# Head-minor layout for the rotated query and key splits, with the DRAM scratch stored once per split and the six-block stacks assembled on load

A Trainium2 kernel in raw Bass, reviewed for correctness before it was run.

## The reference

~~~python
import numpy as np
import jax
import jax.numpy as jnp
def _softmax(x, axis=-1):
    return jax.nn.softmax(x, axis=axis)
def _gelu(x):
    return jax.nn.gelu(x, approximate=True)
def _silu(x):
    return jax.nn.silu(x)
def _sigmoid(x):
    return jax.nn.sigmoid(x)
def _layernorm(x, axis=-1, eps=1e-05):
    m = jnp.mean(x, axis=axis, keepdims=True)
    v = jnp.var(x, axis=axis, keepdims=True)
    return (x - m) / jnp.sqrt(v + eps)
def _scatter_add(tgt, idx, src, axis=0):
    return tgt.at[idx].add(src)
def _segment_sum(src, seg, n):
    return jax.ops.segment_sum(src, seg, n)
kernel_name = 'mk_seq_postln_d1_jaxref_r4_957358'
def setup_inputs(seed: int=0):
    np.random.seed(seed)
    _w = jnp.asarray
    def _L0_attn_setup():
        import jax, jax.numpy as jnp
        import numpy as np
        N_HEAD = 16
        def _rope_cos_sin(T, D):
            half = D // 2
            i = jnp.arange(half, dtype=jnp.float32)
            alpha = 1.0 / 10000.0 ** (2.0 * i / D)
            ang = jnp.arange(T, dtype=jnp.float32)[:, None] * alpha
            return (jnp.cos(ang), jnp.sin(ang))
        def _apply_rope(t, cos, sin):
            half = t.shape[-1] // 2
            xr, xi = (t[..., :half], t[..., half:])
            return jnp.concatenate([xr * cos - xi * sin, xr * sin + xi * cos], axis=-1)
        key = jax.random.key(seed)
        ks = jax.random.split(key, 5)
        B, T, C = (4, 512, 256)
        s = 0.02
        x = jax.random.normal(ks[0], (B, T, C), jnp.float32)
        wq = jax.random.normal(ks[1], (C, C), jnp.float32) * s
        wk = jax.random.normal(ks[2], (C, C), jnp.float32) * s
        wv = jax.random.normal(ks[3], (C, C), jnp.float32) * s
        wp = jax.random.normal(ks[4], (C, C), jnp.float32) * s
        zb = jnp.zeros((C,), jnp.float32)
        return {'x': x, 'wq': wq, 'bq': zb, 'wk': wk, 'bk': zb, 'wv': wv, 'bv': zb, 'wp': wp, 'bp': zb}
    _L0_attn_in = _L0_attn_setup()
    def _L0_ffn_setup():
        import jax, jax.numpy as jnp
        import numpy as np
        TOP_K = 8
        NUM_EXPERTS = 32
        HIDDEN = 256
        EXPERT_DIM = 128
        key = jax.random.key(seed)
        k1, k2, k3, k4 = jax.random.split(key, 4)
        hidden_states = jax.random.normal(k1, (1, 512, HIDDEN), dtype=jnp.float32)
        gate_w = jax.random.normal(k2, (NUM_EXPERTS, HIDDEN), dtype=jnp.float32) * 0.02
        gate_up_w = jax.random.normal(k3, (NUM_EXPERTS, 2 * EXPERT_DIM, HIDDEN), dtype=jnp.float32) * 0.02
        down_w = jax.random.normal(k4, (NUM_EXPERTS, HIDDEN, EXPERT_DIM), dtype=jnp.float32) * 0.02
        return {'hidden_states': hidden_states, 'gate_w': gate_w, 'gate_up_w': gate_up_w, 'down_w': down_w}
    _L0_ffn_in = _L0_ffn_setup()
    _d = {'L0_attn_x': _L0_attn_in['x'], 'L0_attn_wq': _L0_attn_in['wq'], 'L0_attn_bq': _L0_attn_in['bq'], 'L0_attn_wk': _L0_attn_in['wk'], 'L0_attn_bk': _L0_attn_in['bk'], 'L0_attn_wv': _L0_attn_in['wv'], 'L0_attn_bv': _L0_attn_in['bv'], 'L0_attn_wp': _L0_attn_in['wp'], 'L0_attn_bp': _L0_attn_in['bp'], 'L0_ffn_gate_w': _L0_ffn_in['gate_w'], 'L0_ffn_gate_up_w': _L0_ffn_in['gate_up_w'], 'L0_ffn_down_w': _L0_ffn_in['down_w']}
    _x0 = _d['L0_attn_x']
    _d['L0_attn_x'] = jax.random.normal(jax.random.fold_in(jax.random.key(seed), 1), (16, 512, 256), dtype=_x0.dtype)
    del _x0
    return _d
def reference(L0_attn_x, L0_attn_wq, L0_attn_bq, L0_attn_wk, L0_attn_bk, L0_attn_wv, L0_attn_bv, L0_attn_wp, L0_attn_bp, L0_ffn_gate_w, L0_ffn_gate_up_w, L0_ffn_down_w):
    def _L0_attn_ref(x, wq, bq, wk, bk, wv, bv, wp, bp):
        import jax, jax.numpy as jnp
        import numpy as np
        N_HEAD = 16
        def _rope_cos_sin(T, D):
            half = D // 2
            i = jnp.arange(half, dtype=jnp.float32)
            alpha = 1.0 / 10000.0 ** (2.0 * i / D)
            ang = jnp.arange(T, dtype=jnp.float32)[:, None] * alpha
            return (jnp.cos(ang), jnp.sin(ang))
        def _apply_rope(t, cos, sin):
            half = t.shape[-1] // 2
            xr, xi = (t[..., :half], t[..., half:])
            return jnp.concatenate([xr * cos - xi * sin, xr * sin + xi * cos], axis=-1)
        B, T, C = x.shape
        H = N_HEAD
        D = C // H
        def heads(w, b):
            return (x @ w.T + b).reshape(B, T, H, D).transpose(0, 2, 1, 3)
        q, k, v = (heads(wq, bq), heads(wk, bk), heads(wv, bv))
        cos, sin = _rope_cos_sin(T, D)
        q = _apply_rope(q, cos, sin)
        k = _apply_rope(k, cos, sin)
        scale = 1.0 / np.sqrt(D).astype(np.float32)
        att = jnp.einsum('bhtd,bhsd->bhts', q, k) * scale
        causal = jnp.tril(jnp.ones((T, T), bool))
        att = jnp.where(causal, att, jnp.float32(-jnp.inf))
        att = jax.nn.softmax(att, axis=-1)
        y = jnp.einsum('bhts,bhsd->bhtd', att, v)
        y = y.transpose(0, 2, 1, 3).reshape(B, T, C)
        return y @ wp.T + bp
    def _L0_ffn_ref(hidden_states, gate_w, gate_up_w, down_w):
        import jax, jax.numpy as jnp
        import numpy as np
        TOP_K = 8
        NUM_EXPERTS = 32
        HIDDEN = 256
        EXPERT_DIM = 128
        B, S, H = hidden_states.shape
        x = hidden_states.reshape(-1, H)
        logits = x @ gate_w.T
        probs = jax.nn.softmax(logits.astype(jnp.float32), axis=-1)
        top_w, top_idx = jax.lax.top_k(probs, TOP_K)
        top_w = top_w / jnp.sum(top_w, axis=-1, keepdims=True)
        top_w = top_w.astype(x.dtype)
        comb = jnp.sum(jax.nn.one_hot(top_idx, NUM_EXPERTS, dtype=x.dtype) * top_w[..., None], axis=1)
        def body(acc, ws):
            guw, dw, w_e = ws
            gu = x @ guw.T
            g, u = jnp.split(gu, 2, axis=-1)
            y = u * jax.nn.silu(g) @ dw.T
            return (acc + y * w_e[:, None], None)
        init = jnp.zeros_like(x)
        out, _ = jax.lax.scan(body, init, (gate_up_w, down_w, comb.T))
        return out.reshape(B, S, H)
    x = L0_attn_x
    x = _layernorm(x + _L0_attn_ref(x, L0_attn_wq, L0_attn_bq, L0_attn_wk, L0_attn_bk, L0_attn_wv, L0_attn_bv, L0_attn_wp, L0_attn_bp), axis=-1)
    x = _layernorm(x + _L0_ffn_ref(x, L0_ffn_gate_w, L0_ffn_gate_up_w, L0_ffn_down_w), axis=-1)
    return x
_drawn_inputs = setup_inputs
def setup_inputs(seed=0):
    import zlib
    import numpy as np
    out = dict(_drawn_inputs(seed))
    spreads = {'L0_attn_bq': (0.0, 0.8),
     'L0_attn_bk': (0.0, 0.8),
     'L0_attn_bv': (0.0, 0.1),
     'L0_attn_bp': (0.0, 0.1)}
    factors = {'L0_attn_wq': 8.0,
     'L0_attn_wk': 8.0,
     'L0_attn_wv': 4.666,
     'L0_ffn_gate_w': 8.0,
     'L0_ffn_gate_up_w': 8.0,
     'L0_ffn_down_w': 8.0}
    for name, (base, spread) in spreads.items():
        noise = np.random.default_rng([zlib.crc32(name.encode()), seed]).standard_normal(out[name].shape)
        drawn = base * np.exp(spread * noise) if base else spread * noise
        out[name] = jnp.asarray(drawn.astype(out[name].dtype))
    for name, factor in factors.items():
        out[name] = (out[name] * factor).astype(out[name].dtype)
    return out
~~~

## The kernel before

This version passed the check below.

Parts that the change does not touch are left out, as marked.

~~~python
from contextlib import ExitStack
import numpy as np
import concourse.bass as bass
import concourse.mybir as mybir
F32 = mybir.dt.float32
BF16 = mybir.dt.bfloat16
F16 = mybir.dt.float16
I32 = mybir.dt.int32
I16 = mybir.dt.int16
ALU = mybir.AluOpType
ACT = mybir.ActivationFunctionType
AX = mybir.AxisListType
P = 128
B, T, C = 16, 512, 256
H, D = 16, 16
E, F, TOPK = 32, 128, 8
NT = T // P
NC = C // P
NQ = H // 4
HALF = D // 2
EPS = 1e-5
NEG = -1e30
KS = 6 * D
KX = KS + 3
DV = D + 1
VW = NT * H * DV + D
MUNITS = [(3, h, 1) for h in range(4)] + [(2, h, 1) for h in range(4)] + [(1, 0, 2), (1, 2, 2), (0, 0, 4)]
NM = len(MUNITS)
SUNITS = [(0, h, 1) for h in range(4)] + [(1, h, 1) for h in range(4)] + [(2, 0, 2), (2, 2, 2), (3, 0, 4)]
NU = len(SUNITS)
UNIT_OF = {(s, h): u for u, (s, h0, nh) in enumerate(SUNITS) for h in range(h0, h0 + nh)}
LAST_UNIT = [max(u for u, unit in enumerate(SUNITS) if unit[0] == s) for s in range(NT)]
SLOT_X = (0, 1)
SLOT_Q = (2, 3)
SLOT_V = (5, 7)
SLOT_K = (6, 7)
SLOT_X_OUT = (0, 1)
SLOT_ROPE_Q = (2, 3)
SLOT_ROPE_K = (6, 7)
SLOT_VALUES = (5, 6)
SLOT_ROTATE = (3, 7)
SLOT_FIRST = (4, 9)
SLOT_REST = (4, 9)
SLOT_SECOND = (5, 10)
SLOT_LAST = (5, 11)
SLOT_WRITE = (7, 12)
SLOT_DEN = 2
SLOT_RECIP = 4
SLOT_REC_OUT = 6
SLOT_REC_IN = 10
SLOT_NUM = 9
SLOT_DIVIDE = 12
SLOT_PROJECT = (15, 16)
SLOT_ADD = (15, 16)
SLOT_STATS = (16, 17)
SLOT_RSQRT = 20
SLOT_MEAN = 20
SLOT_NORM = 22
SLOT_STORE = 21
SLOT_X1 = (24, 25)
SLOT_X1_OUT = (24, 25)
SLOT_SPLIT = 26
SLOT_LOWER = 29
SLOT_ROUTER = 26
SLOT_ROUTER_IN = 26
SLOT_CHOICE = (26, 27)
SLOT_MASK = 27
SLOT_RANK = 28
SLOT_RANK_IN = 28
SLOT_EXP = 28
SLOT_RESIDUAL = 0
SCATTER_STEPS = 20
SLOT_WEIGHTS = 31
SLOT_TABLE = 10
SLOT_TABLE_OUT = 25
SLOT_TAILS = 27
STEPS = 32
LE = STEPS // NQ
PLACES = [(4, 0), (5, 1), (6, 0), (6, 2), (7, 0), (7, 1), (7, 2), (0, 1), (1, 0), (1, 1), (1, 2)]
MSLOT = {at: m for m, at in enumerate(PLACES)}
MHALF = 4
SPLIT, TURN, TURN_OUT, ROWS_K = (1, 2), (3, 2), 3, 4
PREP_K = 2
BLK, UNIT = 256, 128
GROUPS = ((0, 7), (7, 13), (13, 16))
NG = len(GROUPS)
GMAX = max(hi - lo for lo, hi in GROUPS)
RS = [(hi - lo) * T + UNIT for lo, hi in GROUPS]
NROW = [E * rs + BLK for rs in RS]
YROWS = GMAX * T * TOPK
DUMP = 32767
MB = GMAX * T // UNIT
NBW = E * MB // 2
NPAIR = [(hi - lo) * T * TOPK // BLK - E // 2 for lo, hi in GROUPS]
NSINGLE = 2 * E
NSLOT = [n // 2 + NSINGLE // 4 for n in NPAIR]
SLOT0 = [sum(NSLOT[:g]) for g in range(NG + 1)]
S = SLOT0[-1]
LAG = 2
TWO_Y = 2 * STEPS
RW = 2 * C + 3 * E
NXT = 4
NYR = 7
NIDX = 16
NYG = 3
NREG = 8
RT = 11
VT = 7
WT = 6
NTAB = [n + NSINGLE for n in NPAIR]
TAB0 = [sum(NTAB[:g]) for g in range(NG + 1)]
TB = [0]
# ... lines 113 to 126 left out
NPIECE, NLAG = 4, NT + 2
FIRST_TILE, FIRST_LOAD = 9, 6
PIECES_AT = plan()
TILE_SLOT = {q: k for (k, place), work in PIECES_AT.items() for q, j in work if j == NPIECE - 1}
TILES_AT = {k: [q for q in TILE_SLOT if TILE_SLOT[q] == k] for k in set(TILE_SLOT.values())}
FIRST_SUM, NK = min(k for k, place in PIECES_AT), max(k for k, place in PIECES_AT) + 1
# ... lines 133 to 139 left out
LOADS_AT = loads_plan()
DENSE = SLOT0[NG - 1]
LATER = (2 * SLOT0[1] - 20) // 14 * 14
EARLY_HOMES, LATE_HOMES = list(range(14)), list(range(14, 20)) + list(range(10, 14))
HOMES = [EARLY_HOMES[n % 14] if n < LATER else LATE_HOMES[(n - LATER) % 10] for n in range(2 * S)]
NXR = 20
# ... lines 146 to 150 left out
SINGLES = split_slots()
# ... lines 152 to 161 left out
COLUMNS = table_columns()
# ... lines 163 to 169 left out
LATE_SCATTER = 46
LATE_SPLIT, LATE_LOWER, LATE_WEIGHTS = 37, 38, 40
# ... lines 172 to 179 left out
GROUP_OF = [g for g in range(NG) for _ in range(NSLOT[g])]
# ... lines 181 to 250 left out
                    take(i, "dn", p + E * stage - 1)
                if stage == 1 and p in (2, 3):
                    take(i, "fin", p - 2)
    return bank
ODD_BANK = odd_plan()
def odd_bank(*job):
    return ODD_BANK[job]
def build(nc, x, wq, bq, wk, bk, wv, bv, wp, bp, gate_w, gate_up_w, down_w,
          cos_t, sin_t, ident_h, mask_h, route_h, pads_h, out, NB=B):
    parts_dram = nc.dram_tensor("qk_parts", [B, 2, H * KS, T], BF16, kind="Internal").ap()
    att_dram = nc.dram_tensor("attention", [B, H, 2, D, T], F32, kind="Internal").ap()
    x1_dram = nc.dram_tensor("x1_scratch", [B, T, C], F32, kind="Internal").ap()
    rec_dram = nc.dram_tensor("reciprocals", [B, H, T], F32, kind="Internal").ap()
    xsort = [nc.dram_tensor(f"x_sorted{k}", [NROW[k], RW // 2], I32, kind="Internal").ap() for k in range(NG)]
    ytok = [nc.dram_tensor(f"y_tokens{k}", [YROWS, C], I32, kind="Internal").ap() for k in range(NG)]
    with ExitStack() as ctx:
        def sb(name, shape, dt=F32):
            return ctx.enter_context(nc.sbuf_tensor(name, shape, dt))
        def sem(name):
            return ctx.enter_context(nc.semaphore(name))
# ... lines 271 to 305 left out
        qs, ks = (stacks[:, n, :, :, :] for n in range(2))
        vx = sb("vx", [P, 2 * VW])
        pT = [sb("pT0", [P, 4, T]), sb("pT1", [P, 4, T - P])]
        work = sb("work", [P, 3 * T])
        xin = sb("xin", [P, NT, C])
        xTden = sb("xTden", [P, NC, T])
        ynum = sb("ynum", [P, NC, T])
        den = sb("den", [P, H * T // P])
        qf = sb("qf", [P, 2, T])
        pbuf = sb("pbuf", [P, 2, 3, T], BF16)
        yev = sb("yev", [P, T])
        mn = sb("mn", [P, NT, 4])
        mr = sb("mr", [P, NT, 4])
        mp = sb("mp", [P, NT, 3, 4], BF16)
        mrow = sb("mrow", [12, T], BF16)
        x1 = sb("x1", [P, NT, C])
        x1T = sb("x1T", [P, NC, T])
        eq = x1T[:, :, :].rearrange("p a t -> p (a t)")
        nbm = eq[:, 0:NBW].bitcast(BF16).rearrange("p (e m) -> p e m", e=E)
# ... lines 325 to 350 left out
        xhl_w = xhl_words.bitcast(F32).rearrange("p (t c) -> p t c", t=NT)[:, :, C:C + E]
        xhl_dest = xhl_words.bitcast(I16).rearrange("p (t c) -> p t c", t=NT)[:, :, 2 * C + 2 * E:2 * C + 3 * E]
        xhl_rows = xhl_words.bitcast(I32).rearrange("p (t c) -> p t c", t=NT)
        prep = sb("prep", [P, 3 * C + 3 * E + 8])
        mxd, rinvb, rwide = (prep[:, k * C:(k + 1) * C] for k in range(3))
        mm = prep[:, 3 * C:3 * C + E]
        mgu = prep[:, 3 * C + E:3 * C + 3 * E].rearrange("p (e m) -> p e m", e=E)
        mx2 = prep[:, 3 * C + 3 * E:3 * C + 3 * E + 4].rearrange("p (r m) -> p r m", r=2)
        rcp = prep[:, 3 * C + 3 * E + 4:3 * C + 3 * E + 8].rearrange("p (r m) -> p r m", r=2)
        first_parts = pT[1][:, :, :].rearrange("p h t -> p (h t)").bitcast(BF16).rearrange("p (r a t) -> p r a t", r=2, a=3)
        wv_nat, wp_nat = (pT[0][:, k, :].rearrange("p (m c) -> p m c", m=2) for k in range(2))
        gate_nat = pT[1][0:E, 0, 0:C]
        def flat(v):
            return v.rearrange("p a t -> p (a t)")
        row_homes = [(qs.rearrange("p r h t -> p (r h t)"), 5), (ks.rearrange("p r h t -> p (r h t)"), 5),
                     (flat(pT[1][:, :, :]), 2), (pbuf[:, :, :, :].rearrange("p r a t -> p (r a t)"), 2),
                     (flat(xTden[:, :, :]), 1), (flat(ynum[:, :, :]), 1), (flat(qf[:, :, :]), 1), (flat(x1[:, :, :]), 1),
                     (flat(xin[:, :, :]), 1), (spare[:, :], 1)]
        def row_views(dt, width):
            return [home.bitcast(dt)[:, k * 2 * width:(k + 1) * 2 * width].rearrange("p (m c) -> p m c", m=2)
                    for home, count in row_homes for k in range(count)]
        xnat = row_views(F16, RW)
        xw = [v[:, :, C:C + E] for v in row_views(F32, RW // 2)]
        xrows = row_views(I32, RW // 2)
        xdest = [v[:, :, 2 * C + 2 * E:2 * C + 3 * E] for v in row_views(I16, RW)]
# ... lines 376 to 387 left out
        ps = ctx.enter_context(nc.psum_tensor("ps", [P, 8, 512], F32))
        BANK_G, BANK_U, BANK_PV, BANK_X = (0, 1), (2, 3), 7, (4, 5)
# ... lines 390 to 426 left out
        s_os = [sem(f"s_os{k}") for k in range(2 * NT)]
        N_CST = 16 * (2 + 4 + 3 + 2 + 1)
        N_WNAT = 16 * (4 + 3)
        N_SET = 12
        LN = 10
        def rotated(b, n):
            return x1T if (b, n) == (0, 1) else qf
        def parts(b, n):
            return first_parts if (b, n) == (0, 1) else pbuf[:, :, :, :]
        def part_count(b, n, part):
            return 1 + 2 * part + n if b == 0 else 4 * b + 2 * n + part + 1
        def st_bank(m, u):
            return (NU * m + u) % 3
        def wait(eng, s, value):
            if value > 0:
                eng.wait_ge(s, value)
        def has(i, lo, hi):
            return lo <= i <= hi
        def rows_gu(r):
# ... lines 446 to 485 left out
                return self.values[COLUMNS[n][b]]
        block = ctx.enter_context(nc.Block())
        @block.sync
        def _(sp):
            def constants():
                for dst, src in ((cosT[:, :], cos_t), (sinT[:, :], sin_t)):
                    sp.dma_start(dst, src).then_inc(s_cst, 16)
                for dst, src in ((bqc, bq), (bkc, bk)):
                    for r in range(2):
                        sp.dma_start(dst[:, r:r + 1], src.rearrange("(h r j o) -> r h j o", h=H, r=2, o=1)[r]).then_inc(s_cst, 16)
                for kc in range(NC):
                    sp.dma_start(bvc[:, kc:kc + 1], bv.rearrange("(n p o) -> n p o", p=P, o=1)[kc]).then_inc(s_cst, 16)
                sp.dma_start(bias[:, :], bp.rearrange("(o c) -> o c", o=1).to_broadcast([P, C])).then_inc(s_cst, 16)
                sp.dma_start(x1[:, 0, 0:P], mask_h[0]).then_inc(s_cst, 16)
                sp.dma_start(x1[:, 1, 0:P], mask_h[1]).then_inc(s_cst, 16)
                sp.dma_start(route[:, :], route_h).then_inc(s_cst, 16)
            sp.dma_start(ident[:, :], ident_h).then_inc(s_id, 16)
            for n, src in enumerate((wq, wk)):
                for r in range(2):
                    sp.dma_start(x1T[:, n, r * C:(r + 1) * C],
                                 src.rearrange("(h r j) c -> r h j c", h=H, r=2)[r]).then_inc(s_wnat, 16)
            sp.dma_start(wv_nat, wv.rearrange("(m p) c -> p m c", p=P)).then_inc(s_wnat, 16)
            sp.dma_start(wp_nat, wp.rearrange("(m p) c -> p m c", p=P)).then_inc(s_wnat, 16)
            sp.dma_start(gate_nat, gate_w).then_inc(s_wnat, 16)
            constants()
            for e in range(2):
                load_rows(sp, e)
            for g in range(NG):
                sp.dma_start(xsort[g][E * RS[g]:E * RS[g] + UNIT, :].rearrange("(a b) c -> a (b c)", a=16),
                             pads_h.rearrange("(a b) c -> a (b c)", a=16)).then_inc(s_tail, 16)
            def load_stack(m):
                b, g, r = m // NQ, m % NQ, m % 3
                if g == 0:
                    wait(sp, s_qkw, 192 * (b + 1))
                wait(sp, s_st, NU * (m - 2))
                for n, dst in enumerate((qs, ks)):
                    sp.dma_start(dst[0:KS, r, :, :],
                                 parts_dram[b, n, 4 * KS * g:4 * KS * (g + 1), :].rearrange("(h k) t -> k h t", h=4)).then_inc(s_stk[r], 16)
            def max_rows(m):
                wait(sp, s_mr, m + 1)
                sp.dma_start(qs[KS:KX, m % 3, :, :], mrow[:, :]).then_inc(s_md[m % 3], 16)
            def residual_rows(b):
                wait(sp, s_x1t, 2 * b)
                wait(sp, s_x1s, 16 * b)
                wait(sp, s_lo, b)
                sp.dma_start(x1[:, :, :], x[b].rearrange("(n p) c -> p n c", p=P)).then_inc(s_xr, 16)
            def denominators_in(b):
# ... lines 533 to 538 left out
            def reciprocals_in(b):
# ... lines 540 to 543 left out
                for c in range(NC):
                    src = rec_dram[b][8 * c:8 * c + 8, :].rearrange("h (o t) -> h o t", o=1).to_broadcast([8, D, T])
                    sp.dma_start(xTden[:, c, :], src).then_inc(s_yd, 16)
            def numerators_in(b):
                wait(sp, s_rot, 4 * min(b + 3, NB))
                wait(sp, s_prj, 2 * b)
                for c in range(NC):
                    sp.dma_start(ynum[:, c, :], att_dram[b][8 * c:8 * c + 8, 0]).then_inc(s_yd, 16)
            def write_parts(b, n):
                runs = (((0, 3, 0), (3, 2, 0), (5, 1, 0)), ((0, 3, 0), (3, 2, 1), (5, 1, 2)))[n]
                wait(sp, s_pp, 2 * b + n + 1)
                dst = parts_dram[b, n].rearrange("(p r a) t -> r p a t", r=2, a=6)
                for half in range(2):
                    for at, count, part in runs:
                        src = parts(b, n)[:, half, part:part + count, :] if n == 0 else \
                            parts(b, n)[:, half, part:part + 1, :].to_broadcast([P, count, T])
                        sp.dma_start(dst[half][:, at:at + count, :], src).then_inc(s_qkw, 16)
            x_row = Table(sp, 1, [E * rs for rs in RS])
            tail_regs = [sp.alloc_register(f"tail_{k}") for k in range(NREG)]
            def clear_tail(g, e):
                if e == 0:
                    wait(sp, s_tab, g + 1)
                if e % NREG == 0:
                    sp.load(tail_regs, ztab[0:1, g, e:e + NREG])
                row = sp.snap(tail_regs[e % NREG], min_val=0, max_val=NROW[g] - UNIT)
                sp.dma_start(xsort[g][bass.ds(row, UNIT), :].rearrange("(a b) c -> a (b c)", a=16),
                             pads_h.rearrange("(a b) c -> a (b c)", a=16)).then_inc(s_tail, 16)
            def block_in(n):
# ... lines 572 to 590 left out
                if pieces(n) == 1:
                    src = xsort[g][bass.ds(x_row(n, 0), BLK), :].rearrange("(p m) c -> p m c", m=2)
                    sp.dma_start(xrows[HOMES[n]], src).then_inc(s_xs[HOMES[n]], 16)
                    return
                for m in range(2):
                    sp.dma_start(xrows[HOMES[n]][:, m, :], xsort[g][bass.ds(x_row(n, m), UNIT), :]).then_inc(s_xs[HOMES[n]], 16)
            def sum_in(q):
# ... lines 598 to 603 left out
                rows = ytok[g][first * P * TOPK:(first + 1) * P * TOPK, :].rearrange("(p k) c -> p k c", k=TOPK)
                sp.dma_start(yg[:, r, :, :].bitcast(I32), rows).then_inc(s_yg[r], 16)
            def sum_rows(q):
                b, t = q // NT, q % NT
# ... lines 608 to 677 left out
        def _(pool):
# ... lines 679 to 720 left out
            load_x(1)
            nc.gpsimd.memset(ks[KS:KX, :, :, :], 1.0).then_inc(s_ones, 1)
            pool.wait_ge(s_ones, 1)
            nc.gpsimd.memset(vx[:, :], 1.0).then_inc(s_ones, 1)
# ... lines 725 to 750 left out
        def _(pe):
# ... lines 752 to 760 left out
            odd = Odd()
            def xpose4(k, src):
                for n in range(4):
                    last = nc.tensor.transpose(ps[:, k, n * P:(n + 1) * P], src(n), ident[:, :])
                return last
            pe.wait_ge(s_id, 16)
            pe.wait_ge(s_wnat, N_WNAT)
            for n, m in enumerate((0, 1)):
                xpose4(n, lambda k: x1T[:, m, (k % 2) * C + (k // 2) * P:(k % 2) * C + (k // 2) * P + P]).then_inc(s_wT, 1)
# ... lines 770 to 797 left out
            def p1_transpose(b, kc):
                wait(pe, s_xin, 16 * (b + 1))
                k = odd.take(s_xT, 2 * b + kc + 1, "x", b, kc)
                xpose4(k, lambda n: xin[:, n, kc * P:(kc + 1) * P]).then_inc(s_p1t, 1)
            def p1_qk(b, n, half):
                wait(pe, s_xT, 2 * b + 2)
                w = (wqT, wkT)[n]
# ... lines 805 to 813 left out
                    t = 2 * v + m
                    for kc in range(NC):
                        last = mmul(ps[:, k, m * C:(m + 1) * C], xTden[:, kc, t * P:(t + 1) * P], wvT[:, kc, :],
                                    start=(kc == 0), stop=(kc == NC - 1))
                last.then_inc(s_p1v, 1)
            def max_unit(at, m):
                tt, h0, nh = MUNITS[m]
                r, n = at % 3, (tt + 1) * P
                if m == 0:
                    wait(pe, s_stk[r], 32 * (at // 3 + 1))
                k = odd.take(s_red, NM * at + m + 1, "max", at, m)
                for a in range(nh):
                    h = h0 + a
                    mmul(ps[:, k, a * n:(a + 1) * n], qs[0:KS, r, h, tt * P:(tt + 1) * P], ks[0:KS, r, h, 0:n],
                         start=True, stop=False)
                    last = mmul(ps[:, k, a * n + tt * P:(a + 1) * n], identb[:, :], maskq[:, :], start=False, stop=True)
                last.then_inc(s_mx, 1)
            def max_transpose(at):
                wait(pe, s_spl, at + 1)
# ... lines 833 to 1047 left out
        def _(act):
            def actv(o, i, f, **k):
                return nc.scalar.activation(o, i, f, **k)
            for n, dst in enumerate((wqT, wkT, wvT, wpT)):
                act.wait_ge(s_wT, n + 1)
                actv(dst[:, :, :].rearrange("p a b -> p (a b)"), ps[:, n, :], ACT.Copy).then_inc(s_wev, 1)
            act.wait_ge(s_wT, 5)
            actv(gateT[:, :, :].rearrange("p a b -> p (a b)"), ps[:, 4, 0:2 * E], ACT.Copy).then_inc(s_wev, 1)
            def scale_rows(stage, e):
                n = e + E * stage - 1
# ... lines 1058 to 1062 left out
            def prepare(stage, e):
                n = e + E * stage - 1
                if 0 <= n < E:
                    act.wait_ge(s_str, n + 1)
                    actv(gu_hi[:, n].rearrange("p a b f -> p (a b f)"), ps[:, odd_bank("gu", n), :], ACT.Copy).then_inc(s_shi, 1)
                    act.wait_ge(s_dtr, n + 1)
                    act.wait_ge(s_mm, n + 1)
                    actv(products(n, 1)[:, 0, :], ps[:, odd_bank("dn", n), 0:C], ACT.Copy, scale=mm[:, n:n + 1]).then_inc(s_dev, 1)
                    if n >= 2:
                        act.wait_ge(s_dm, n - 1)
                    actv(sizes(n % 2), ps[:, odd_bank("dn", n), 0:C], ACT.Abs, scale=mm[:, n:n + 1]).then_inc(s_dev, 1)
                    if n + 2 < E:
                        load_rows(act, n + 2)
                if stage == 1 and e == 3:
                    act.wait_ge(s_fin, 2)
                    actv(rinvb, ps[:, odd_bank("fin", 1), 0:C], ACT.Copy).then_inc(s_rb, 1)
                n = e - 5
                if stage == 1 and 0 <= n < E // 2:
                    act.wait_ge(s_dsc, n + 1)
                    actv(dn[:, 2 * n:2 * n + 2, 0, :], scaled(n % 2), ACT.Copy).then_inc(s_dhi, 1)
            def x_out(b, kc):
                wait(act, s_p1t, 2 * b + kc + 1)
                actv(xTden[:, kc, :], ps[:, odd_bank("x", b, kc), :], ACT.Copy).then_inc(s_xT, 1)
            def x1_out(b, kc):
                wait(act, s_gt, b)
# ... lines 1088 to 1090 left out
                wait(act, s_x1t, 2 * b + kc + 1)
                actv(x1T[:, kc, :], ps[:, odd_bank("x1", b, kc), :], ACT.Copy).then_inc(s_x1T, 1)
            def router_exp(b):
                wait(act, s_rt, RT * b + RT)
                actv(le[:, :, :], lg[:, :, :], ACT.Exp).then_inc(s_le, 1)
            def max_out(at):
                wait(act, s_mt, at + 1)
                m = at - 1
                if m >= 0:
                    wait(act, s_md[m % 3], 16 * (m // 3 + 1))
                actv(mrow[:, :], ps[0:12, odd_bank("turn", at), :].bitcast(BF16)[:, 0:T], ACT.Copy).then_inc(s_mr, 1)
            def part_copy(b, n, part):
                at = 2 * b + n
                if part == 0:
                    wait(act, s_rot, 2 * at + 2)
                    if b > 0:
                        wait(act, s_qkw, 96 * at)
                else:
                    wait(act, s_rest, at + 1)
                actv(parts(b, n)[:, :, part, :], rotated(b, n)[:, :, :], ACT.Copy).then_inc(s_part, 1)
            def values(b, v):
                wait(act, s_p1v, 2 * b + v + 1)
                at = (b % 2) * VW + 2 * v * H * DV
                dst = vx[:, at:at + 2 * H * DV].rearrange("p (m h d) -> p m h d", m=2, h=H)
                actv(dst[:, :, :, 0:D], ps[:, odd_bank("v", b, v), :].rearrange("p (m h d) -> p m h d", m=2, h=H),
                     ACT.Copy).then_inc(s_vx, 1)
            def ln_norm(b):
                wait(act, s_nb, b + 1)
                for t in range(NT):
                    actv(x1[:, t, :], x1[:, t, :], ACT.Identity, bias=nb[:, t:t + 1], scale=rs[:, t:t + 1]).then_inc(s_x1, 1)
            def exp(i, g, k, a):
                m, s, h = NQ * i + g, k // 2, 2 * (k % 2) + a
# ... lines 1123 to 1128 left out
                actv(pT[s % 2][:, h0:h0 + nh, 0:n], ps[:, st_bank(m, u), 0:nh * n].rearrange("p (a n) -> p a n", a=nh), ACT.Exp,
                     scale=float(1.0 / np.sqrt(np.float32(D)))).then_inc(s_exp, 1)
            def upper_rows(b):
                wait(act, s_x1, NT * (b + 1))
                wait(act, s_scat, 512 * b)
                actv(xhl[:, :, 0:C], x1[:, :, :], ACT.Copy).then_inc(s_hi, 1)
            def attention_out(i, g):
                n = NQ * i + g
                wait(act, s_pv, 4 * (n + 1))
                wait(act, s_yw, 16 * n)
                actv(yev[:, :], ps[:, BANK_PV, :], ACT.Copy).then_inc(s_yv, 1)
            def attention_store(i, g):
                wait(act, s_yv, NQ * i + g + 1)
                act.dma_start(att_dram[i, 4 * g:4 * g + 4].rearrange("h w d t -> (h w d) t"), yev[:, :]).then_inc(s_yw, 16)
            expert = Table(act, 0, [E - 1] * NG)
            def block_copy(n):
# ... lines 1145 to 1148 left out
                wait(act, s_xt, n + 1)
                actv(xT[:, n % NXT, :, :].rearrange("p k t -> p (k t)"), ps[:, BANK_X[n % 2], :].bitcast(F16), ACT.Copy).then_inc(s_xe, 1)
            def tanh(s):
                for a in range(2):
# ... lines 1153 to 1162 left out
            def row_indices(n):
                width = 2 // pieces(n)
                for b in range(pieces(n)):
                    c = 2 * (n % NIDX) + b
                    actv(yidx[:, c:c + width].rearrange("p (m o) -> p m o", o=1),
                         xdest[HOMES[n]][:, b:b + width, bass.ds(expert(n, b), 1)], ACT.Copy).then_inc(s_iy, 1)
                    actv(ywt[:, c:c + width].rearrange("p (m o) -> p m o", o=1),
                         xw[HOMES[n]][:, b:b + width, bass.ds(expert(n, b), 1)], ACT.Copy).then_inc(s_iy, 1)
            def upper(s):
                wait(act, s_t2, s + 1)
                wait(act, s_d, 2 * (s - 1))
                actv(hh[:, s % 2, :], hf[:, s % 2, :], ACT.Copy).then_inc(s_hh, 1)
            def rows_copy(n):
                if y_on_vector(n):
# ... lines 1177 to 1256 left out
        def _(dve):
            V = nc.vector
            dve.wait_ge(s_id, 16)
            dve.wait_ge(s_cst, N_CST)
            V.tensor_copy(identb[:, :], ident[:, :]).then_inc(s_set, 1)
            V.tensor_copy(identh[:, :], ident[:, :]).then_inc(s_set, 1)
# ... lines 1263 to 1270 left out
            for kc in range(NC):
                V.tensor_copy(x1[:, 2 + kc, 0:P], bvc[:, kc:kc + 1].to_broadcast([P, P])).then_inc(s_set, 1)
            dve.wait_ge(s_set, N_SET)
            def measure(stage, e):
                if stage == 0:
                    r = e % 2
                    dve.wait_ge(s_row[r], 16 * (e // 2 + 1))
                    V.tensor_reduce(mx2[:, r, :], rows_gu(r), axis=AX.X, op=ALU.max,
                                    apply_absolute_value=True).then_inc(s_sv, 1)
                    dve.wait_ge(s_sv, 3 * e + 1)
                    V.tensor_scalar_max(mgu[:, e, :], mx2[:, r, :], 1e-15).then_inc(s_sv, 1)
# ... lines 1282 to 1287 left out
            def lower_weights(stage, e):
                n = e + E * stage - 1
                if 0 <= n < E:
                    dve.wait_ge(s_shi, n + 1)
                    V.tensor_tensor(gu_lo[:, n].rearrange("p a b f -> p (a b f)"), ps[:, odd_bank("gu", n), :],
                                    gu_hi[:, n].rearrange("p a b f -> p (a b f)"), ALU.subtract).then_inc(s_slo, 1)
            def prepare(stage, e):
                n = e + E * stage - 1
                if 0 <= n < E:
                    dve.wait_ge(s_dev, 2 * n + 2)
                    if n > 0:
                        dve.wait_ge(s_dm, n)
                    V.tensor_tensor(mxd, sizes(n % 2), mxd if n else sizes(0), ALU.max).then_inc(s_dm, 1)
                if stage == 1 and e == 2:
                    dve.wait_ge(s_fin, 1)
# ... lines 1303 to 1320 left out
                if stage == 1 and 0 <= n < E // 2:
                    dve.wait_ge(s_dhi, n + 1)
                    V.tensor_tensor(dn[:, 2 * n:2 * n + 2, 1, :], scaled(n % 2), dn[:, 2 * n:2 * n + 2, 0, :],
                                    ALU.subtract).then_inc(s_dlo, 1)
            def rope(b, n, half):
                if b > 0:
                    wait(dve, s_pp, 2 * b + n)
                else:
                    wait(dve, s_rot, 2 * n)
                bias = (bqc, bkc)[n]
                wait(dve, s_p1q, 4 * b + 2 * n + half + 1)
                for dst, tab_ in ((rotated(b, n)[:, half, :], cosT), (ynum[:, 1 - half, :], sinT)):
                    V.scalar_tensor_tensor(out=dst, in0=ps[:, odd_bank("qk", b, n, half), :], scalar=bias[:, half:half + 1], in1=tab_[:, :],
                                           op0=ALU.add, op1=ALU.mult).then_inc(s_rope, 1)
            def rotate(b, n):
                wait(dve, s_rope, 8 * b + 4 * n + 4)
                q = rotated(b, n)
                V.tensor_tensor(q[:, 0, :], q[:, 0, :], ynum[:, 0, :], ALU.subtract).then_inc(s_rot, 1)
                V.tensor_tensor(q[:, 1, :], q[:, 1, :], ynum[:, 1, :], ALU.add).then_inc(s_rot, 1)
            def rest(b, n):
                at = 2 * b + n
                wait(dve, s_rot, 2 * at + 2)
                wait(dve, s_part, part_count(b, n, 0))
                q = rotated(b, n)[:, :, :]
                V.tensor_tensor(q, q, parts(b, n)[:, :, 0, :], ALU.subtract).then_inc(s_rest, 1)
            def last_part(b, n):
                at = 2 * b + n
                wait(dve, s_rest, at + 1)
                wait(dve, s_part, part_count(b, n, 1))
                V.tensor_tensor(parts(b, n)[:, :, 2, :], rotated(b, n)[:, :, :], parts(b, n)[:, :, 1, :],
                                ALU.subtract).then_inc(s_pp, 1)
            def reduce_unit(at, m):
                tt, h0, nh = MUNITS[m]
                n = (tt + 1) * P
                wait(dve, s_mx, NM * at + m + 1)
                V.tensor_reduce(mn[:, tt, h0:h0 + nh],
                                ps[:, odd_bank("max", at, m), 0:nh * n].rearrange("p (a n) -> p a n", a=nh),
                                axis=AX.X, op=ALU.max, negate=True).then_inc(s_red, 1)
            def split_max(m):
                wait(dve, s_red, NM * m + NM)
# ... lines 1361 to 1363 left out
                wait(dve, s_spl2, at + 1)
                V.tensor_tensor(mr[:, :, :], mn[:, :, :], mp[:, :, 0, :], ALU.subtract).then_inc(s_spl2, 1)
                wait(dve, s_spl2, at + 2)
                V.tensor_copy(mp[:, :, 1, :], mr[:, :, :]).then_inc(s_spl2, 1)
                wait(dve, s_spl2, at + 3)
                V.tensor_tensor(mp[:, :, 2, :], mr[:, :, :], mp[:, :, 1, :], ALU.subtract).then_inc(s_spl, 1)
            def router_in(b):
                wait(dve, s_gt, b + 1)
# ... lines 1372 to 1382 left out
            def router_mask(b):
# ... lines 1384 to 1386 left out
                V.tensor_tensor(msk, lg2[:, :, :], lg[:, :, :], ALU.not_equal).then_inc(s_rt, 1)
                V.tensor_tensor(lg[:, :, :], lg[:, :, :], along(v8[:, :, 0], E), ALU.subtract).then_inc(s_rt, 1)
            def rank_in(b):
                wait(dve, s_rank, b + 1)
# ... lines 1391 to 1420 left out
            def block_table(g, part):
                n = [TB[g] + (0, 7, 13, 17, 27, 33, 40, 43)[part]]
                def step(ins):
                    n[0] += 1
                    ins.then_inc(s_tcomp, 1)
                    wait(dve, s_tcomp, n[0])
                def running(src):
                    step(V.tensor_copy(cum[0][:, 16:], src))
                    for k in range(5):
                        at, to = cum[k % 2], cum[1 - k % 2]
                        step(V.tensor_tensor(to[:, 16:], at[:, 16:], at[:, 16 - 2 ** k:16 + E - 2 ** k], ALU.add))
                def lanes(col, count, size):
                    step(V.tensor_scalar(ind, cum[1][:, 16:], jcol[0], None, ALU.is_le))
                    step(V.tensor_reduce(col[:, 3:4], ind, axis=AX.X, op=ALU.add))
# ... lines 1435 to 1502 left out
            def lower_rows(b):
                wait(dve, s_hi, b + 1)
                V.tensor_tensor(xhl[:, :, C:2 * C], x1[:, :, :], xhl[:, :, 0:C], ALU.subtract).then_inc(s_lo, 1)
            def gated(s):
                wait(dve, s_th, tanhs(s))
# ... lines 1508 to 1514 left out
            def lower(s):
                wait(dve, s_hh, s + 1)
                V.tensor_tensor(hl[:, s % 2, :], hf[:, s % 2, :], hh[:, s % 2, :], ALU.subtract).then_inc(s_h, 1)
            def rows_copy(n):
                if not y_on_vector(n):
# ... lines 1520 to 1530 left out
            def total(q, part):
                a, at, r = fin[q % (2 * NT)], 7 * q, q % 2
                rows = yg[:, q % NYG, :, :]
                if part == 0:
                    wait(dve, s_yg[q % NYG], 16 * (q // NYG + 1))
                    V.tensor_tensor(rows[:, 0:4, :], rows[:, 0:4, :], rows[:, 4:8, :], ALU.add).then_inc(s_cmb, 1)
                elif part == 1:
                    wait(dve, s_cmb, at + 1)
                    V.tensor_tensor(rows[:, 0:2, :], rows[:, 0:2, :], rows[:, 2:4, :], ALU.add).then_inc(s_cmb, 1)
                    wait(dve, s_cmb, at + 2)
                    wait(dve, s_os[q % (2 * NT)], 16 * (q // (2 * NT)))
                    V.tensor_tensor(a, rows[:, 0, :], rows[:, 1, :], ALU.add).then_inc(s_cmb, 1)
                elif part == 2:
                    wait(dve, s_cmb, at + 3)
# ... lines 1545 to 1564 left out
            def last_norm(q):
                a, r = fin[q % (2 * NT)], q % (2 * NT)
                wait(dve, s_rs2, q // NT + 1)
                V.tensor_scalar(a, a, lmv[:, r, 0:1], lrs[:, r:r + 1], ALU.subtract, ALU.mult).then_inc(s_nrm, 1)
            def reciprocals(b):
                wait(dve, s_dn, 16 * (b + 1))
# ... lines 1571 to 1574 left out
            def split_bias():
# ... lines 1576 to 1580 left out
                V.tensor_copy(biasp[0:1, :], part[0][0:1, :]).then_inc(s_bias, 1)
                V.tensor_tensor(bias[:, :], bias[:, :], part[0], ALU.subtract).then_inc(s_bias, 1)
                dve.wait_ge(s_bias, 5)
                V.tensor_copy(part[1], bias[:, :]).then_inc(s_bias, 1)
                dve.wait_ge(s_bias, 6)
                V.tensor_copy(biasp[32:33, :], part[1][32:33, :]).then_inc(s_bias, 1)
                V.tensor_tensor(bias[:, :], bias[:, :], part[1], ALU.subtract).then_inc(s_bias, 1)
                dve.wait_ge(s_bias, 8)
                V.tensor_copy(biasp[64:65, :], bias[64:65, :]).then_inc(s_bias, 1)
# ... lines 1590 to 1694 left out
                    router_weights(NB - 1)
                if i <= NB + 1:
                    end_of_routing(i, e)
            for q in range(B * NT - NLAG, B * NT):
                last_norm(q)
def tables():
    i = np.arange(HALF, dtype=np.float32)
    alpha = (np.float32(1.0) / np.power(np.float32(10000.0), np.float32(2.0) * i / np.float32(D))).astype(np.float32)
    ang = np.arange(T, dtype=np.float32)[:, None] * alpha
    rows = np.tile(ang.T, (H, 1))
    cos_t, sin_t = np.cos(rows).astype(np.float32), np.sin(rows).astype(np.float32)
    r = np.arange(P)
    above = np.where(r[None, :] > r[:, None], np.float32(NEG), np.float32(0))
    route = np.concatenate([r[:, None], r[:, None] + P] + [np.tile(np.arange(E) * rs + 1, (P, 1)) for rs in RS] +
                           [np.tile(np.arange(MB) * UNIT, (P, 1)), np.tile(np.arange(NT) * (P - 1) * TOPK, (P, 1)),
                            r[:, None] * TOPK + np.arange(GMAX)[None, :] * T * TOPK - 1], 1)
    pads = np.zeros((UNIT, RW), np.int16)
    pads[:, 2 * C + 2 * E:] = DUMP
    return {"cos_t": cos_t, "sin_t": sin_t, "ident_h": np.eye(P, dtype=np.float32),
            "mask_h": np.ascontiguousarray(np.stack([above, above.T])),
            "route_h": np.ascontiguousarray(route.astype(np.float32)),
            "pads_h": pads.view(np.int32)}
_INS = ["L0_attn_x", "L0_attn_wq", "L0_attn_bq", "L0_attn_wk", "L0_attn_bk", "L0_attn_wv", "L0_attn_bv",
        "L0_attn_wp", "L0_attn_bp", "L0_ffn_gate_w", "L0_ffn_gate_up_w", "L0_ffn_down_w"]
def kernel(**inputs):
# ... lines 1720 to 1724 left out
    args = [nc.dram_tensor(name, a.shape, mybir.dt.from_np(a.dtype), kind="ExternalInput").ap()
            for name, a in arrays.items()]
    out = nc.dram_tensor("out", (B, T, C), F32, kind="ExternalOutput").ap()
# ... lines 1728 to 1730 left out
~~~

## The change

The change stores each of the three bf16 splits of q and k once in DRAM, instead of writing the six-block expansion that the scores matmul needs. Partitions of the q/k projections are reordered to (j, h), so that one DMA per operand and batch writes all splits as rows of 16 per split. `load_stack` then builds the 96-row stack with three row-range loads of 3, 2 and 1 splits. The splits of k are kept in reverse column order, so that every range is contiguous.

~~~diff
--- before.py
+++ after.py
@@ -256,9 +256,9 @@
 def odd_bank(*job):
     return ODD_BANK[job]
 def build(nc, x, wq, bq, wk, bk, wv, bv, wp, bp, gate_w, gate_up_w, down_w,
           cos_t, sin_t, ident_h, mask_h, route_h, pads_h, out, NB=B):
-    parts_dram = nc.dram_tensor("qk_parts", [B, 2, H * KS, T], BF16, kind="Internal").ap()
+    parts_dram = nc.dram_tensor("qk_parts", [B, 2, 3 * D, H, T], BF16, kind="Internal").ap()
     att_dram = nc.dram_tensor("attention", [B, H, 2, D, T], F32, kind="Internal").ap()
     x1_dram = nc.dram_tensor("x1_scratch", [B, T, C], F32, kind="Internal").ap()
     rec_dram = nc.dram_tensor("reciprocals", [B, H, T], F32, kind="Internal").ap()
     xsort = [nc.dram_tensor(f"x_sorted{k}", [NROW[k], RW // 2], I32, kind="Internal").ap() for k in range(NG)]
@@ -311,9 +311,9 @@
         xTden = sb("xTden", [P, NC, T])
         ynum = sb("ynum", [P, NC, T])
         den = sb("den", [P, H * T // P])
         qf = sb("qf", [P, 2, T])
-        pbuf = sb("pbuf", [P, 2, 3, T], BF16)
+        pbuf = sb("pbuf", [P, 3, 2, T], BF16)
         yev = sb("yev", [P, T])
         mn = sb("mn", [P, NT, 4])
         mr = sb("mr", [P, NT, 4])
         mp = sb("mp", [P, NT, 3, 4], BF16)
@@ -356,15 +356,15 @@
         mm = prep[:, 3 * C:3 * C + E]
         mgu = prep[:, 3 * C + E:3 * C + 3 * E].rearrange("p (e m) -> p e m", e=E)
         mx2 = prep[:, 3 * C + 3 * E:3 * C + 3 * E + 4].rearrange("p (r m) -> p r m", r=2)
         rcp = prep[:, 3 * C + 3 * E + 4:3 * C + 3 * E + 8].rearrange("p (r m) -> p r m", r=2)
-        first_parts = pT[1][:, :, :].rearrange("p h t -> p (h t)").bitcast(BF16).rearrange("p (r a t) -> p r a t", r=2, a=3)
+        first_parts = pT[1][:, :, :].rearrange("p h t -> p (h t)").bitcast(BF16).rearrange("p (a r t) -> p a r t", r=2, a=3)
         wv_nat, wp_nat = (pT[0][:, k, :].rearrange("p (m c) -> p m c", m=2) for k in range(2))
         gate_nat = pT[1][0:E, 0, 0:C]
         def flat(v):
             return v.rearrange("p a t -> p (a t)")
         row_homes = [(qs.rearrange("p r h t -> p (r h t)"), 5), (ks.rearrange("p r h t -> p (r h t)"), 5),
-                     (flat(pT[1][:, :, :]), 2), (pbuf[:, :, :, :].rearrange("p r a t -> p (r a t)"), 2),
+                     (flat(pT[1][:, :, :]), 2), (pbuf[:, :, :, :].rearrange("p a r t -> p (a r t)"), 2),
                      (flat(xTden[:, :, :]), 1), (flat(ynum[:, :, :]), 1), (flat(qf[:, :, :]), 1), (flat(x1[:, :, :]), 1),
                      (flat(xin[:, :, :]), 1), (spare[:, :], 1)]
         def row_views(dt, width):
             return [home.bitcast(dt)[:, k * 2 * width:(k + 1) * 2 * width].rearrange("p (m c) -> p m c", m=2)
@@ -432,8 +432,10 @@
         def rotated(b, n):
             return x1T if (b, n) == (0, 1) else qf
         def parts(b, n):
             return first_parts if (b, n) == (0, 1) else pbuf[:, :, :, :]
+        def part_column(n, part):
+            return (part, 2 - part)[n]
         def part_count(b, n, part):
             return 1 + 2 * part + n if b == 0 else 4 * b + 2 * n + part + 1
         def st_bank(m, u):
             return (NU * m + u) % 3
@@ -491,9 +493,10 @@
                 for dst, src in ((cosT[:, :], cos_t), (sinT[:, :], sin_t)):
                     sp.dma_start(dst, src).then_inc(s_cst, 16)
                 for dst, src in ((bqc, bq), (bkc, bk)):
                     for r in range(2):
-                        sp.dma_start(dst[:, r:r + 1], src.rearrange("(h r j o) -> r h j o", h=H, r=2, o=1)[r]).then_inc(s_cst, 16)
+                        sp.dma_start(dst[:, r:r + 1], src.rearrange("(h r j o) -> r j h o", h=H, r=2, o=1)[r],
+                                     allow_slow_non_contiguous=True).then_inc(s_cst, 16)
                 for kc in range(NC):
                     sp.dma_start(bvc[:, kc:kc + 1], bv.rearrange("(n p o) -> n p o", p=P, o=1)[kc]).then_inc(s_cst, 16)
                 sp.dma_start(bias[:, :], bp.rearrange("(o c) -> o c", o=1).to_broadcast([P, C])).then_inc(s_cst, 16)
                 sp.dma_start(x1[:, 0, 0:P], mask_h[0]).then_inc(s_cst, 16)
@@ -502,9 +505,9 @@
             sp.dma_start(ident[:, :], ident_h).then_inc(s_id, 16)
             for n, src in enumerate((wq, wk)):
                 for r in range(2):
                     sp.dma_start(x1T[:, n, r * C:(r + 1) * C],
-                                 src.rearrange("(h r j) c -> r h j c", h=H, r=2)[r]).then_inc(s_wnat, 16)
+                                 src.rearrange("(h r j) c -> r j h c", h=H, r=2)[r]).then_inc(s_wnat, 16)
             sp.dma_start(wv_nat, wv.rearrange("(m p) c -> p m c", p=P)).then_inc(s_wnat, 16)
             sp.dma_start(wp_nat, wp.rearrange("(m p) c -> p m c", p=P)).then_inc(s_wnat, 16)
             sp.dma_start(gate_nat, gate_w).then_inc(s_wnat, 16)
             constants()
@@ -515,13 +518,17 @@
                              pads_h.rearrange("(a b) c -> a (b c)", a=16)).then_inc(s_tail, 16)
             def load_stack(m):
                 b, g, r = m // NQ, m % NQ, m % 3
                 if g == 0:
-                    wait(sp, s_qkw, 192 * (b + 1))
+                    wait(sp, s_qkw, 32 * (b + 1))
                 wait(sp, s_st, NU * (m - 2))
                 for n, dst in enumerate((qs, ks)):
-                    sp.dma_start(dst[0:KS, r, :, :],
-                                 parts_dram[b, n, 4 * KS * g:4 * KS * (g + 1), :].rearrange("(h k) t -> k h t", h=4)).then_inc(s_stk[r], 16)
+                    at = 0
+                    for count in (3, 2, 1):
+                        first = (0, 3 - count)[n]
+                        sp.dma_start(dst[at * D:(at + count) * D, r, :, :],
+                                     parts_dram[b, n, first * D:(first + count) * D, 4 * g:4 * g + 4, :]).then_inc(s_stk[r], 16)
+                        at += count
             def max_rows(m):
                 wait(sp, s_mr, m + 1)
                 sp.dma_start(qs[KS:KX, m % 3, :, :], mrow[:, :]).then_inc(s_md[m % 3], 16)
             def residual_rows(b):
@@ -549,16 +556,11 @@
                 wait(sp, s_prj, 2 * b)
                 for c in range(NC):
                     sp.dma_start(ynum[:, c, :], att_dram[b][8 * c:8 * c + 8, 0]).then_inc(s_yd, 16)
             def write_parts(b, n):
-                runs = (((0, 3, 0), (3, 2, 0), (5, 1, 0)), ((0, 3, 0), (3, 2, 1), (5, 1, 2)))[n]
                 wait(sp, s_pp, 2 * b + n + 1)
-                dst = parts_dram[b, n].rearrange("(p r a) t -> r p a t", r=2, a=6)
-                for half in range(2):
-                    for at, count, part in runs:
-                        src = parts(b, n)[:, half, part:part + count, :] if n == 0 else \
-                            parts(b, n)[:, half, part:part + 1, :].to_broadcast([P, count, T])
-                        sp.dma_start(dst[half][:, at:at + count, :], src).then_inc(s_qkw, 16)
+                sp.dma_start(parts_dram[b, n].rearrange("(q j) h t -> (j h) q t", q=6),
+                             parts(b, n).rearrange("p a r t -> p (a r) t")).then_inc(s_qkw, 16)
             x_row = Table(sp, 1, [E * rs for rs in RS])
             tail_regs = [sp.alloc_register(f"tail_{k}") for k in range(NREG)]
             def clear_tail(g, e):
                 if e == 0:
@@ -819,9 +821,9 @@
             def max_unit(at, m):
                 tt, h0, nh = MUNITS[m]
                 r, n = at % 3, (tt + 1) * P
                 if m == 0:
-                    wait(pe, s_stk[r], 32 * (at // 3 + 1))
+                    wait(pe, s_stk[r], 96 * (at // 3 + 1))
                 k = odd.take(s_red, NM * at + m + 1, "max", at, m)
                 for a in range(nh):
                     h = h0 + a
                     mmul(ps[:, k, a * n:(a + 1) * n], qs[0:KS, r, h, tt * P:(tt + 1) * P], ks[0:KS, r, h, 0:n],
@@ -1103,12 +1105,12 @@
                 at = 2 * b + n
                 if part == 0:
                     wait(act, s_rot, 2 * at + 2)
                     if b > 0:
-                        wait(act, s_qkw, 96 * at)
+                        wait(act, s_qkw, 16 * at)
                 else:
                     wait(act, s_rest, at + 1)
-                actv(parts(b, n)[:, :, part, :], rotated(b, n)[:, :, :], ACT.Copy).then_inc(s_part, 1)
+                actv(parts(b, n)[:, part_column(n, part), :, :], rotated(b, n)[:, :, :], ACT.Copy).then_inc(s_part, 1)
             def values(b, v):
                 wait(act, s_p1v, 2 * b + v + 1)
                 at = (b % 2) * VW + 2 * v * H * DV
                 dst = vx[:, at:at + 2 * H * DV].rearrange("p (m h d) -> p m h d", m=2, h=H)
@@ -1341,14 +1343,14 @@
                 at = 2 * b + n
                 wait(dve, s_rot, 2 * at + 2)
                 wait(dve, s_part, part_count(b, n, 0))
                 q = rotated(b, n)[:, :, :]
-                V.tensor_tensor(q, q, parts(b, n)[:, :, 0, :], ALU.subtract).then_inc(s_rest, 1)
+                V.tensor_tensor(q, q, parts(b, n)[:, part_column(n, 0), :, :], ALU.subtract).then_inc(s_rest, 1)
             def last_part(b, n):
                 at = 2 * b + n
                 wait(dve, s_rest, at + 1)
                 wait(dve, s_part, part_count(b, n, 1))
-                V.tensor_tensor(parts(b, n)[:, :, 2, :], rotated(b, n)[:, :, :], parts(b, n)[:, :, 1, :],
+                V.tensor_tensor(parts(b, n)[:, part_column(n, 2), :, :], rotated(b, n)[:, :, :], parts(b, n)[:, part_column(n, 1), :, :],
                                 ALU.subtract).then_inc(s_pp, 1)
             def reduce_unit(at, m):
                 tt, h0, nh = MUNITS[m]
                 n = (tt + 1) * P
@@ -1700,9 +1702,9 @@
 def tables():
     i = np.arange(HALF, dtype=np.float32)
     alpha = (np.float32(1.0) / np.power(np.float32(10000.0), np.float32(2.0) * i / np.float32(D))).astype(np.float32)
     ang = np.arange(T, dtype=np.float32)[:, None] * alpha
-    rows = np.tile(ang.T, (H, 1))
+    rows = np.repeat(ang.T, H, axis=0)
     cos_t, sin_t = np.cos(rows).astype(np.float32), np.sin(rows).astype(np.float32)
     r = np.arange(P)
     above = np.where(r[None, :] > r[:, None], np.float32(NEG), np.float32(0))
     route = np.concatenate([r[:, None], r[:, None] + P] + [np.tile(np.arange(E) * rs + 1, (P, 1)) for rs in RS] +
~~~

## The check

The check is the build for the chip, then a run in the instruction-level simulator with its race detector on. The run must end, and the outputs must be finite and agree with the reference within bounds. The ways it can end:

A. it passes
B. a data race: two accesses to the same memory (SBUF, PSUM or DRAM) that nothing orders, a PSUM bank conflict among them
C. a semaphore race: a wait that different increments can meet, or an increment or clear that is not ordered with a wait and can change what the wait sees
D. deadlock or hang: instructions wait on each other for ever, whether the build finds the cycle, the simulator stops, or the run times out
E. NaN or inf turns up in an output or on the way
F. wrong values: finite, but they differ from the reference by more than the check allows
G. a read of memory that was never written or still holds another tile's data, or an access out of bounds
H. the build refuses the kernel: no space, an operand or instruction that the hardware rules do not allow, or a check of the builder such as low-precision accumulation
I. the chip stops the program with an error

## The review, before the run

**Layout of the projections.** Partition p now means j*16+h.
- The weights load as `(h r j) c -> r j h c` and the biases as `(h r j o) -> r j h o`. The cosine and sine rows become `np.repeat(ang.T, H, axis=0)`, so row j*16+h holds angle j.
- All three agree. Rope pairs half 0 and half 1 on the same partition, so it needs no other change.
- The shapes `[8, 16, 256]` into `[128, 256]` and `[8, 16, 1]` into `[128, 1]` have the same form as the earlier `[16, 8, ...]` loads. `N_CST` and `N_WNAT` still match, because the DMA counts are unchanged.

**DRAM layout.** `"(q j) h t -> (j h) q t"` has j stride H·T and h stride T, so (j h) merges into 128 rows of stride T.
- The source `(a r)` gives q = 2a+r, so the DRAM row is 16a + 8r + j. That is split column a, feature 8r+j.
- Both sides are `[128, 6, 512]`.
- `first_parts` holds 4·384 words, or 3072 bf16, which is 3·2·512.

**Stack contents.** The counts 3, 2, 1 fill partitions 0–47, 48–79 and 80–95, so all 96 rows are written.
- For q, the columns are 0,1,2,0,1,0.
- For k, `first = 3 - count` picks columns 0,1,2,1,2,2. With `(part, 2 - part)[n]` these are splits 2,1,0,1,0,0.
- The products are q0k2, q1k1, q2k0, q0k1, q1k0 and q0k0. This is the earlier set in another order, so only fp32 rounding differs.
- Rows 96–98 for the maxima are untouched.

**s_qkw.** There is one DMA per (b, n), so 32 per batch.
- `load_stack` waits for `32 * (b + 1)`, and `part_copy` waits for `16 * at`.
- For at=2 the wait is 32, so both first writes have fully landed. For at=3 it is 48.
- A later write cannot supply these counts. It needs `s_pp`, which follows the `part_copy` that waits. The waits therefore accept only full counts.

**s_stk.** Six DMAs give 96 per stack, and the visible PE wait is `96 * (at // 3 + 1)`. A slot is reloaded only after `wait(sp, s_st, NU * (m - 2))`, so the scores of m-3 are done. Increments of m+3 cannot arrive before the wait for m has been met.

**pbuf and first_parts.** ACT writes splits 0 and 1, and DVE writes split 2, all through `part_column`.
- `rest` reads column `part_column(n, 0)` after `s_part`. `last_part` reads split 1 after the next `s_part` value. The DMA waits for `s_pp`.
- On reuse, DVE's write of split 2 follows ACT's `s_qkw` wait through `s_part`.
- For (0, 1), the split that covers `gate_nat` is now the last one, written by DVE. ACT passed `act.wait_ge(s_wT, 5)` before any `part_copy`, so the gate transpose has finished reading.
- `first_parts` shares `pT[1]` with the exponentials. Those need scores from a stack loaded after `s_qkw` reached 32.
- The row homes use only the flat view of `pbuf`, whose size is unchanged. Later row loads come from the same SP stream that waited for `s_qkw`.

**Build.** The bias source now steps 16 elements between partitions, and `allow_slow_non_contiguous=True` is passed for that. The DMA rules call this slow, with one descriptor per element, but not illegal. At 128 elements per column it stays far below descriptor limits. DMA destinations starting at partitions 48 and 80 are not engine operands.

**Least trust.** The lines left out deserve the least trust. An unseen wait on `s_qkw` at the old 96 or 192 scale would hang, and another four-dimensional index into `pbuf` in the old order would not fit the new shape or could address wrong data. An unseen `s_stk` wait at the old scale of 32 would be weak but would follow the `max_unit` wait in PE order. The builder keyword is the other item that the shown code does not confirm. Every visible use is converted consistently.

A 0.84, B 0.03, C 0.02, D 0.03, E 0.005, F 0.03, G 0.01, H 0.03, I 0.005

Forecast: A

## The result

The version passed the check. It also gave the right result on a Trainium2 chip.

## Which parts matter

Each of these was run through the same check:

- the change without its part at lines 519 to 560 (from `wait(sp, s_qkw, 192 * (b + 1))`) of the kernel before: was refused by the build ("ValueError: Input dims and shape must have the same length. input_dims = [["p", "r", "a"], ["t"]], input_shape = [48, 16, 512] /   line 1731, in kernel: build(nc, *args, out) /   line 490, in build: @block.sync")
- the change without its part at lines 823 to 1110 (from `wait(pe, s_stk[r], 32 * (at // 3 + 1))`) of the kernel before: was refused by the build ("AssertionError: activation free size mismatch: AP[0] has 1536 elements per partition, AP[1] has 1024 elements per partition /   line 1049, in build: @block.scalar /   line 1194, in _: part_copy(0, n, part)")

## Why

The version passes because layout, order of splits and semaphore counts all moved together.

**Partition order.** The new load `src.rearrange("(h r j) c -> r j h c", h=H, r=2)[r]` puts feature j of half r of head h on partition 16j+h. The biases use `r j h o`. The tables use `np.repeat(ang.T, H, axis=0)`, so rows 16j to 16j+15 all hold angle j. Had `np.tile` stayed, partition 16j+h would have held the angle of h mod 8, which is finite and wrong (not run).

**DRAM rows.** `"(q j) h t -> (j h) q t"` with q=6 meets a source of six rows, q = 2a+r. Column a, half r, feature j lands in row 16a+8r+j. Each split is therefore sixteen contiguous rows, equally arranged for q and k. `first_parts` also fits: 4·384 fp32 words are 3072 bf16, which is 3·2·512.

**Order of splits.** The loop `for count in (3, 2, 1)` gives q columns 0,1,2,0,1,0 and, through `first = (0, 3 - count)[n]`, k columns 0,1,2,1,2,2. `part_column` stores split s of k in column 2−s. The six products are q0k2, q1k1, q2k0, q0k1, q1k0 and q0k0, the same set as before. With k stored in plain order, q1k0 and q2k0 would be lost and q1k2 and q2k2 taken in their place (not run).

**`s_qkw`.** `write_parts` now issues one DMA of 16 per (b, n), so 32 per batch and 512 over 16 batches.
- `load_stack` waits for `32 * (b + 1)`.
- `part_copy` waits for `16 * at`, so at=2 needs 32, both writes of batch 0, and at=3 needs 48.
- A write at position at waits for `s_pp`, which follows that `part_copy`. It cannot help to fill the count the copy waits for.
- The old factor of 192 would ask for 576 at b=2, and 96 would ask for 576 at at=6. Both exceed 512 and could never be met (not run).

**`s_stk`.** Two operands with three row ranges each give six DMAs, 96 per stack. `max_unit` waits for `96 * (at // 3 + 1)`. The slot is loaded again only after `wait(sp, s_st, NU * (m - 2))`. With 32 left in place, PE could read the stack while other row ranges were still landing (not run).

**Reuse of `pbuf` and `first_parts`.** ACT writes splits 0 and 1, and DVE writes split 2 after `wait(dve, s_part, part_count(b, n, 1))`. That carries ACT's `s_qkw` wait over to DVE. In `first_parts` the words of `gate_nat` lie in column 0, which is split 2 of k. ACT has passed `act.wait_ge(s_wT, 5)` before its first part copy.

**What the partial runs decide.** Both were refused by the build.
- Without the lines 519–560 part, the old rearrange pattern, written for two dimensions, meets the three-dimensional `parts_dram[b, n]` of shape [48, 16, 512].
- Without the lines 823–1110 part, `[:, :, part, :]` picks 3·512 = 1536 elements against 1024.

They show that those shapes are coupled. Neither was simulated, so no run isolates a semaphore count, the k column order or the table change. Those rest on the code and on the pass of the whole. The places of `load_stack`, `write_parts` and `block_in` in SP's order are in lines left out.

## On a chip

This version also gave the right result on a Trainium2 chip. The Trainium skill's page "DMA: Bandwidth & Descriptors" says that only the full count shows that all data has landed, and that an intermediate value does not tell which bytes have. The changed waits shown ask for the full total of the writes or row loads they depend on.

## The review in hindsight

The forecast was right. The deciding step was to recount each semaphore from its DMAs: one write per (b, n) against `32 * (b + 1)` and `16 * at`, and six loads per stack against `96 * (at // 3 + 1)`. The second was to write out the columns 0,1,2,1,2,2 and map them back through `(part, 2 - part)[n]`, which showed the same six products. The review also placed `gate_nat` under split 2, which DVE writes, a change of writer for those words that is easy to overlook.

One line was firmer than its support: "Later row loads come from the same SP stream that waited for `s_qkw`." The order of `block_in` against `load_stack` is in lines left out, so the shown code does not prove it. The pass is consistent with it.

## What to carry to other kernels

When several DMAs are merged into one or one is split into several, recount the increments per trip and compare every wait on that semaphore, on each engine, with the new total. The two partial runs here were stopped by shapes, so the build caught these two mismatches of shape, while no run shows that a stale count would be caught. The Trainium skill's page "DMA: Bandwidth & Descriptors" makes the count matter, because an intermediate value does not tell which bytes have landed. When a stack is assembled from slices, write out the index lists of both operands and check the resulting pairs.
